# A change to a kernel

A Trainium2 kernel in raw Bass for eight cores. Each change is traced through the code before it is run; then its result is given, and at the end why.

## The inputs

From the reference program:

~~~python
kernel_name = 'mk_xattn_ffn_d2_seqx_r8_0dd54a'
~~~

The reference program's inputs, by name, type and shape, before any split over the cores:

~~~text
x: float32 [8, 256, 256]
ctx_2048: float32 [8, 64, 256]
L0_xattn_ln_w: float32 [256]
L0_xattn_ln_b: float32 [256]
L0_xattn_wq: float32 [2048, 256]
L0_xattn_wq_scale: float32 []
L0_xattn_q_in_scale: float32 [256]
L0_xattn_wqx: float32 [2048, 256]
L0_xattn_wqx_scale: float32 []
L0_xattn_qx_in_scale: float32 [256]
L0_xattn_wk: float32 [1024, 256]
L0_xattn_wk_scale: float32 []
L0_xattn_k_in_scale: float32 [256]
L0_xattn_wv: float32 [1024, 256]
L0_xattn_wv_scale: float32 []
L0_xattn_v_in_scale: float32 [256]
L0_xattn_w_kv_x: float32 [2048, 256]
L0_xattn_qln_w: float32 [128]
L0_xattn_qln_b: float32 [128]
L0_xattn_kln_w: float32 [128]
L0_xattn_kln_b: float32 [128]
L0_xattn_qxln_w: float32 [128]
L0_xattn_qxln_b: float32 [128]
L0_xattn_kxln_w: float32 [128]
L0_xattn_kxln_b: float32 [128]
L0_xattn_wproj: float32 [256, 4096]
L0_xattn_proj_w_scale: float32 []
L0_xattn_proj_in_scale: float32 []
L0_xattn_proj_smooth: float32 [4096]
L0_ffn_expert_bias: float32 [8]
L0_ffn_gate_w: float32 [8, 256]
L0_ffn_w1: float32 [8, 128, 256]
L0_ffn_w2: float32 [8, 256, 128]
L0_ffn_w3: float32 [8, 128, 256]
L0_ffn_sw1: float32 [128, 256]
L0_ffn_sw2: float32 [256, 128]
L0_ffn_sw3: float32 [128, 256]
L1_xattn_wq: float32 [256, 256]
L1_xattn_bq: float32 [256]
L1_xattn_wkv: float32 [512, 256]
L1_xattn_bkv: float32 [512]
L1_xattn_wp: float32 [256, 256]
L1_xattn_bp: float32 [256]
L1_ffn_select_weight: float32 [8, 256, 8]
L1_ffn_select_mean_diff: float32 [8, 256]
L1_ffn_imp_center: float32 [8]
L1_ffn_imp_slope: float32 [8]
L1_ffn_lora_update: float32 [8, 256, 8]
L1_ffn_lora_degen: float32 [8, 256, 8]
L1_ffn_bias_w: float32 [8, 256]
L1_ffn_debias_w: float32 [8, 256]
~~~

## The kernel

This version passes the check below. Parts that the changes do not touch are left out, as marked.

~~~python
import concourse.bass as bass
from concourse import mybir
from contextlib import ExitStack
import numpy as np
F32 = mybir.dt.float32
F32R = mybir.dt.float32r
BF16 = mybir.dt.bfloat16
F16 = mybir.dt.float16
U16 = mybir.dt.uint16
U32 = mybir.dt.uint32
ALU = mybir.AluOpType
ACT = mybir.ActivationFunctionType
AX = mybir.AxisListType
CORES = 8
B, S, SC, D, HD = 1, 256, 64, 256, 128
G, NH = 8, 16
KT = D // 128
TT = S // 128
NG = G * HD
EPS = 1e-5
FP8_MAX = 448.0
HEAD_SCALE = 1.0 / float(np.sqrt(HD))
Q_IN, QX_IN, K_IN, V_IN = range(4)
# ... lines 24 to 29 left out
        self.engine, self.semaphore, self.count = engine, semaphore, 0
    def tick(self, instruction):
        self.count += 1
        return instruction.then_inc(self.semaphore, 1)
    def settle(self):
        self.engine.wait_ge(self.semaphore, self.count)
# ... lines 36 to 38 left out
def keep_busy(nc, bank, ident, products):
    for _ in range(products):
        nc.tensor.matmul(bank[:, 0:128], ident[:], ident[:], start=True, stop=True)
def spread(column, shape):
    return column.unsqueeze(2).to_broadcast(shape)
class Programs:
    def __init__(self, sync, gpsimd, scalar, vector, tensor):
        self.sync, self.gpsimd, self.scalar, self.vector, self.tensor = sync, gpsimd, scalar, vector, tensor
def attention_layer0(nc, sem, sb, early_sb, ps, P, work, w_q, xs_parts, x, ctxT, x1, x1_ready, ident, minus_half,
                     kT_done, q_done, qT_ready):
    PROJECTED_LATER, CAT_SLOTS = 3, 4
    STEPS = range(-2, NH + PROJECTED_LATER)
    KINDS = (K_IN, Q_IN, QX_IN, V_IN)
    K_BANKS, CK_BANK, V_BANK, CV_BANKS = ((2, 3), (6, 7)), 4, 5, (5, 4)
    CHUNK = 512
    HALF_G = CHUNK // HD
    w_out = sb("w_out", [128, 2 * NH, D], BF16)
    params = sb("params", [128, PARAMS])
    vin = params[:, 0:KT * 6].rearrange("p (t n) -> p t n", t=KT)
# ... lines 58 to 60 left out
    in_scale = sb("in_scale", [128, 4, KT])
    in_affine = sb("in_affine", [128, 4, KT, 2])
# ... lines 63 to 68 left out
    xs_hi, xs_lo = xs_parts[:, 0], xs_parts[:, 1]
    k_rstd = sb("k_rstd", [128, 2, TT, HALF_G])
    k_shift = sb("k_shift", [128, 2, HALF_G])
    kx_var = sb("kx_var", [2 * SC, HALF_G])
    kx_rstd = sb("kx_rstd", [2 * SC, HALF_G])
    kx_shift = sb("kx_shift", [2 * SC, HALF_G])
    kxT = sb("kxT", [128, HALF_G, 2, SC])
    vx = sb("vx", [2 * SC, NG])
    q_stats = sb("q_stats", [128, TT, 4, 3])
# ... lines 78 to 80 left out
    p = sb("p", [128, 2, TT, S])
# ... lines 82 to 84 left out
    pT = sb("pT", [128, 2, TT, S])
    pxT = sb("pxT", [TT * SC, 2, S])
    y = sb("y", [128, 2, 2 * S], BF16)
    clipped = sb("clipped", [128, 2, 2 * S], F16)
    cat = sb("cat", [128, CAT_SLOTS, 2, S], F16)
    kT, v, qT = (work[:, i * G * S:(i + 1) * G * S] for i in range(3))
    q_work = work[:, 3 * G * S:3 * G * S + 3 * TT * 4 * HD].rearrange("p (a t n) -> p a t n", a=3, t=TT)
    q_raw, q_norm = q_work[:, 0:2], q_work[:, 2]
    kT = kT.rearrange("p (g s) -> p g s", g=G)
# ... lines 94 to 98 left out
    y_in = early_sb("y_in", [128, 4, KT * S], BF16)
    clipped_in = early_sb("clipped_in", [128, 2, KT * S], F16)
    xq = early_sb("xq", [128, 2, KT, S], F16)
    k_stats = early_sb("k_stats", [128, 2, TT, HALF_G, 3])
    k_var = early_sb("k_var", [128, 2, TT, HALF_G])
    k_norm = early_sb("k_norm", [128, TT, NG])
    kx_stats = early_sb("kx_stats", [2 * SC, HALF_G, 3])
    kx_norm = early_sb("kx_norm", [2 * SC, CHUNK])
    ps_q, ps_s = ps[:, 0:2], ps[:, 2:4]
    ps_pxT = ps[:, 4, 0:128]
# ... lines 109 to 115 stand in the diff
    (params_in, ctx_in, w_kx_in, w_vx_in, w_k0_in, w_k1_in, w_v0_in, w_v1_in, w_out_in, x_in, consts_ready,
     scales_ready, exp_warmed, blocks_zeroed) = semaphores(
# ... lines 118 to 125 stand in the diff
                                      "kT0_ready kT1_ready v_done v0_ready v1_ready")
    (kx_done, kx_var_ready, kx_rstd_ready, kx_shift_ready, kx_norm_ready, kxT_done, kxT_ready, vx_done,
     vx_ready) = semaphores("kx_done kx_var_ready kx_rstd_ready kx_shift_ready kx_norm_ready kxT_done kxT_ready "
                            "vx_done vx_ready")
    (q_raw_ready, q_var_ready, q_rstd_ready, q_shift_ready, q_norm0_ready, q_norm1_ready, qT_done) = semaphores(
        "q_raw_ready q_var_ready q_rstd_ready q_shift_ready q_norm0_ready q_norm1_ready qT_done")
    (scores_done, top_ready, exp_ready, p_ready, pT_done, pT_ready, pv_done, y_ready, cat_ready,
     out_done) = semaphores("scores_done top_ready exp_ready p_ready pT_done pT_ready pv_done y_ready cat_ready out_done")
    dve_order, pool_order = semaphores("dve_order pool_order")
    def head(i):
        return 0 <= i < NH
    def scored(step):
        return {-2: 0, -1: -1}.get(step, step + 1)
    def group_at(step, ahead):
        g, odd = divmod(step + ahead, 2)
        return g if not odd and 0 <= g < G else None
    def raws_done(g):
        return TT * g
    def sync(sp):
        sp.dma_start(x[:], P["x"][0].rearrange("(p t) d -> p t d", p=128)).then_inc(x_in, 16)
        sp.dma_start(params[:], P["params"]).then_inc(params_in, 16)
        sp.dma_start(ctxT[:].rearrange("p t a s -> p (t a s)"), P["ctxT"]).then_inc(ctx_in, 16)
        for which, loaded in enumerate((w_kx_in, w_vx_in)):
            for half in range(2):
                sp.dma_start(w_kvx[:, which, half].rearrange("p t n -> p (t n)"), P["w_kvx"][which, half]
                             ).then_inc(loaded, 16)
    def gpsimd(pool, beside):
        pool_ticks = Ticks(pool, pool_order)
        tick, settle = pool_ticks.tick, pool_ticks.settle
        def keys_or_values_in(which, half, loaded):
            nc.gpsimd.dma_start(w_kv[:, which, half].rearrange("p t n -> p (t n)"), P["w_kv"][which, half]
                                ).then_inc(loaded, 16)
        def queries_in(g):
            nc.gpsimd.dma_start(w_q[:, g].rearrange("p t n -> p (t n)"), P["w_q"][g]).then_inc(w_q_in[g], 16)
        def output_in():
            nc.gpsimd.dma_start(w_out[:].rearrange("p c n -> p (c n)"), P["w_out"]).then_inc(w_out_in, 16)
        def power(var, out, var_ready, value, ready):
            pool.wait_ge(var_ready, value)
            rows, columns = out.shape
            nc.gpsimd.tensor_tensor(out, var, minus_half[0:rows, 0:columns], ALU.pow).then_inc(ready, 1)
# ... lines 166 to 172 left out
        def queries_normalised(g):
            pool.wait_ge(q_shift_ready, g + 1)
            wait(pool, qT_done, 2 * g)
            for j in range(4):
                cols = slice(j * HD, (j + 1) * HD)
                last = nc.gpsimd.tensor_scalar(q_norm[:, 0, cols], q_raw[:, g % 2, 0, cols], q_rstd[:, 0, j:j + 1],
                                               q_shift[:, j:j + 1], ALU.mult, ALU.add)
            last.then_inc(q_norm0_ready, 1)
        nc.gpsimd.memset(minus_half[:], -0.5).then_inc(consts_ready, 1)
        tick(nc.gpsimd.memset(ident[:], 0.0))
        keys_or_values_in(0, 0, w_k0_in)
        settle()
        nc.gpsimd.affine_select(out=ident[:], in_=ident[:], compare_op=ALU.not_equal, fill=1.0, base=0,
# ... lines 186 to 189 left out
        power(mv[:, :, 1], rstd[:], x_var_ready, 1, x_rstd_ready)
# ... lines 191 to 198 left out
        power(kx_var[:], kx_rstd[:], kx_var_ready, 1, kx_rstd_ready)
        keys_power(1)
        for g in range(4, G):
            queries_in(g)
        for n in STEPS:
            if (g := group_at(n, 4)) is not None:
                queries_power(g)
            if (g := group_at(n, 4)) is not None:
                queries_normalised(g)
# ... lines 208 to 220 stand in the diff
        def context_normalised():
            act.wait_ge(kx_shift_ready, 1)
            act.wait_ge(kx_rstd_ready, 1)
            for j in range(HALF_G):
                cols = slice(j * HD, (j + 1) * HD)
                last = nc.scalar.activation(kx_norm[:, cols], ps_kx[:, cols], ACT.Identity, scale=kx_rstd[:, j:j + 1],
                                            bias=kx_shift[:, j:j + 1])
            last.then_inc(kx_norm_ready, 1)
        def context_values_out(c):
            act.wait_ge(vx_done, c + 1)
            nc.scalar.activation(vx[:, c * CHUNK:(c + 1) * CHUNK], ps[:, CV_BANKS[c]], ACT.Copy
                                 ).then_inc(vx_ready, 1)
        def keys_normalised(half):
            act.wait_ge(k_shift_ready, half + 1)
            for j in range(HALF_G):
                at = half * CHUNK + j * HD
                last = nc.scalar.activation(k_norm[:, 0, at:at + HD], ps[:, K_BANKS[half][0], j * HD:(j + 1) * HD],
                                            ACT.Identity, scale=k_rstd[:, half, 0, j:j + 1],
                                            bias=k_shift[:, half, j:j + 1])
            last.then_inc(k_norm0_ready, 1)
        def keys_out(half):
            act.wait_ge(kT_done, 2 * half + 1)
            first = half * HALF_G
            nc.scalar.activation(kT[:, first:first + 2].rearrange("p g s -> p (g s)"), ps[:, K_BANKS[half][0]],
                                 ACT.Identity, scale=vec[:, 2:3], bias=vec[:, 3:4]).then_inc(kT0_ready, 1)
        def values_out(half):
            act.wait_ge(v_done, 2 * half + 1)
            nc.scalar.activation(v[:, 0, half * CHUNK:(half + 1) * CHUNK], ps[:, V_BANK], ACT.Copy
                                 ).then_inc(v0_ready, 1)
        def first_queries_normalised():
            act.wait_ge(q_shift_ready, 1)
            for j in range(4):
                cols = slice(j * HD, (j + 1) * HD)
                last = nc.scalar.activation(q_norm[:, 0, cols], ps_q[:, 0, cols], ACT.Identity,
                                            scale=q_rstd[:, 0, j:j + 1], bias=q_shift[:, j:j + 1])
            last.then_inc(q_norm0_ready, 1)
        def first_queries_out():
            act.wait_ge(qT_done, 1)
            nc.scalar.activation(qT[:, 0, 0, :], ps_q[:, 0, :], ACT.Identity, scale=q_affine[:, 0, 0:1],
                                 bias=q_affine[:, 0, 1:2]).then_inc(qT_ready, 1)
        def queries_raw(g):
            for t in range(TT):
                act.wait_ge(q_done, TT * g + t + 1)
                wait(act, (q_norm0_ready, q_norm1_ready)[t], g - 1)
                nc.scalar.activation(q_raw[:, g % 2, t, :], ps_q[:, t, :], ACT.Copy).then_inc(q_raw_ready, 1)
        def queries_out(g):
            for kind in range(2):
                act.wait_ge(qT_done, 2 * g + kind + 1)
                wait(act, scores_done, TT * (2 * g - 2))
                nc.scalar.activation(qT[:, g % 2, kind, :], ps_q[:, kind, :], ACT.Identity,
                                     scale=q_affine[:, kind, 0:1], bias=q_affine[:, kind, 1:2]).then_inc(qT_ready, 1)
        def exponentials(i):
            s = i % 2
            wait(act, pT_done, i - 1)
            for t in range(TT):
                act.wait_ge(top_ready, TT * i + t + 1)
                nc.scalar.activation(p[:, s, t], ps_s[:, t, 0:S], ACT.Exp, bias=top[:, s, t, 0:1],
                                     accum_out=total[:, s, t, 0:1])
                nc.scalar.activation(px[:, s, t], ps_s[:, t, S:S + SC], ACT.Exp, bias=top[:, s, t, 1:2],
# ... lines 280 to 288 left out
        def over_smooth(i):
            act.wait_ge(pv_done, i + 1)
            wait(act, cat_ready, i - 1)
            for part in range(2):
                c = part * NH + i
                last = nc.scalar.activation(y[:, i % 2, part * S:(part + 1) * S], ps_o[i][:, part, :], ACT.Copy,
# ... lines 295 to 297 left out
        nc.scalar.activation(exp_warm[:], minus_half[:, 0:1], ACT.Exp).then_inc(exp_warmed, 1)
        act.wait_ge(affine_ready, 1)
        act.wait_ge(zT_done, 1)
        input_scaled(0)
        input_scaled(1)
        act.wait_ge(scales_ready, 1)
# ... lines 304 to 328 stand in the diff
            if n >= 0 and head(scored(n)):
                exponentials(scored(n))
            if n == 0:
                act.wait_ge(blocks_zeroed, 1)
            if n == NH - 1:
# ... lines 334 to 339 left out
    def vector(dve, beside):
        ticks = Ticks(dve, dve_order)
        tick, settle = ticks.tick, ticks.settle
        def input_parameters():
            for kind in range(4):
                tick(nc.vector.tensor_scalar(inv_in[:, kind, :], vin[:, :, 2 + kind], FP8_SHIFT, None, ALU.mult))
# ... lines 346 to 348 left out
            for i, kind in enumerate(KINDS):
                last = nc.vector.tensor_tensor(in_affine[:, kind], vin[:, :, 0:2],
                                               spread(inv_in[:, kind], [128, KT, 2]), ALU.mult)
            last.then_inc(affine_ready, 1)
        def parameters():
            for kind in range(4):
                tick(nc.vector.tensor_scalar(in_scale[:, kind, :], vin[:, :, 2 + kind], sca[:, kind:kind + 1], FP8_SHIFT,
# ... lines 356 to 360 left out
            for kind in range(2):
                tick(nc.vector.tensor_scalar(q_affine[:, kind, :], vec[:, 4 * kind:4 * kind + 2], HEAD_SCALE, None,
                                             ALU.mult))
            settle()
            nc.vector.tensor_copy(in_scale[:, 0, 0:1], in_scale[:, 0, 0:1]).then_inc(scales_ready, 1)
        def statistics(src):
# ... lines 367 to 372 left out
            nc.vector.tensor_scalar(mv[:, :, 1], mv[:, :, 1], 1.0 + EPS, EPS * EPS, ALU.mult, ALU.add
                                    ).then_inc(x_var_ready, 1)
        def normalised():
            dve.wait_ge(x_rstd_ready, 1)
            for t in range(TT):
                last = nc.vector.tensor_scalar(z[:, t, :], x[:, t, :], mv[:, t, 0:1], rstd[:, t:t + 1],
                                               ALU.subtract, ALU.mult)
            last.then_inc(z_ready, 1)
        def fp8_rounded(values, clipped, out):
            tick(nc.vector.tensor_scalar(clipped, values, FP8_TOP, -FP8_TOP, ALU.min, ALU.max))
# ... lines 383 to 388 stand in the diff
            fp8_rounded(y_in[:, i], clipped_in[:, i % 2], xq[:, i % 2].rearrange("p k s -> p (k s)")
# ... lines 390 to 395 stand in the diff
                    in1=xs_hi[:, KINDS[i], kt, :].bitcast(F32), op0=ALU.mult, op1=ALU.subtract)
            last.then_inc(xs_ready, 1)
        def pair_statistics(stats, src):
            tick(nc.vector.bn_stats(stats.rearrange("p a n -> p (a n)"), src.rearrange("p (a f) -> p f a", a=2)))
# ... lines 400 to 410 stand in the diff
            dve.wait_ge(k_rstd_ready, half + 1)
            nc.vector.scalar_tensor_tensor(out=k_shift[:, half], in0=k_stats[:, half, 0, :, 1], scalar=-1.0,
                                           in1=k_rstd[:, half, 0], op0=ALU.mult, op1=ALU.mult
                                           ).then_inc(k_shift_ready, 1)
        def keys_normalised(half):
            for j in range(HALF_G):
                at = half * CHUNK + j * HD
                last = nc.vector.tensor_scalar(k_norm[:, 1, at:at + HD], ps[:, K_BANKS[half][1], j * HD:(j + 1) * HD],
                                               k_stats[:, half, 1, j, 1:2], k_rstd[:, half, 1, j:j + 1], ALU.subtract,
                                               ALU.mult)
            last.then_inc(k_norm1_ready, 1)
        def keys_out(half):
            dve.wait_ge(kT_done, 2 * half + 2)
            first = half * HALF_G + 2
            nc.vector.tensor_scalar(kT[:, first:first + 2].rearrange("p g s -> p (g s)"), ps[:, K_BANKS[half][1]],
                                    vec[:, 2:3], vec[:, 3:4], ALU.mult, ALU.add).then_inc(kT1_ready, 1)
        def values_out(half):
            dve.wait_ge(v_done, 2 * half + 2)
            nc.vector.tensor_copy(v[:, 1, half * CHUNK:(half + 1) * CHUNK], ps[:, V_BANK]).then_inc(v1_ready, 1)
        def context_statistics():
            dve.wait_ge(kx_done, 1)
            for j in range(0, HALF_G, 2):
                pair_statistics(kx_stats[:, j:j + 2], ps_kx[:, j * HD:(j + 2) * HD])
            variances(kx_var[:], kx_stats[:, :, 2], kx_var_ready)
        def context_shifts():
            dve.wait_ge(kx_rstd_ready, 1)
            nc.vector.scalar_tensor_tensor(out=kx_shift[:], in0=kx_stats[:, :, 1], scalar=-1.0, in1=kx_rstd[:],
                                           op0=ALU.mult, op1=ALU.mult).then_inc(kx_shift_ready, 1)
        def context_keys_out():
# ... lines 440 to 450 stand in the diff
                last = nc.vector.tensor_scalar(q_norm[:, 1, cols], ps_q[:, 1, cols], q_stats[:, 1, j, 1:2],
                                               q_rstd[:, 1, j:j + 1], ALU.subtract, ALU.mult)
            last.then_inc(q_norm1_ready, 1)
        def first_queries_out():
            dve.wait_ge(qT_done, 2)
            nc.vector.tensor_scalar(qT[:, 0, 1, :], ps_q[:, 1, :], q_affine[:, 1, 0:1], q_affine[:, 1, 1:2], ALU.mult,
                                    ALU.add).then_inc(qT_ready, 1)
        def query_statistics(g):
            for t in range(TT):
                dve.wait_ge(q_raw_ready, raws_done(g - 1) + t + 1)
                wait(dve, q_norm1_ready, g)
                for j in range(0, 4, 2):
                    pair_statistics(q_stats[:, t, j:j + 2], q_raw[:, g % 2, t, j * HD:(j + 2) * HD])
        def query_variances():
            variances(q_var[:], q_stats[:, :, :, 2], q_var_ready)
        def query_shifts(g):
            dve.wait_ge(q_rstd_ready, g + 1)
            wait(dve, q_norm0_ready, g)
            nc.vector.scalar_tensor_tensor(out=q_shift[:], in0=q_stats[:, 0, :, 1], scalar=-1.0, in1=q_rstd[:, 0, :],
                                           op0=ALU.mult, op1=ALU.mult).then_inc(q_shift_ready, 1)
        def queries_normalised(g):
            wait(dve, qT_done, 2 * g)
            for j in range(4):
                cols = slice(j * HD, (j + 1) * HD)
                last = nc.vector.tensor_scalar(q_norm[:, 1, cols], q_raw[:, g % 2, 1, cols], q_stats[:, 1, j, 1:2],
                                               q_rstd[:, 1, j:j + 1], ALU.subtract, ALU.mult)
            last.then_inc(q_norm1_ready, 1)
        def tops(i):
            s = i % 2
            for t in range(TT):
                dve.wait_ge(scores_done, TT * i + t + 1)
                nc.vector.tensor_reduce(top[:, s, t, 0:1], ps_s[:, t, 0:S], AX.X, ALU.max, negate=True)
                nc.vector.tensor_reduce(top[:, s, t, 1:2], ps_s[:, t, S:S + SC], AX.X, ALU.max, negate=True
# ... lines 484 to 499 left out
        def result(t):
            dve.wait_ge(out_done, NH)
            nc.vector.scalar_tensor_tensor(out=x1[:, t], in0=ps_out[:, t], scalar=out_scale[:, 0:1], in1=x[:, t],
                                           op0=ALU.mult, op1=ALU.add).then_inc(x1_ready, 1)
        dve.wait_ge(x_in, 16)
        statistics(x)
        dve.wait_ge(params_in, 16)
# ... lines 507 to 546 stand in the diff
                queries_normalised(1)
            if head(n - 2):
                output_rounded(n - 2)
            if (g := group_at(n, 5)) is not None:
                query_statistics(g)
            if n >= 0 and head(scored(n)):
                probabilities(scored(n))
            if (g := group_at(n, 4)) is not None and g != 1:
                query_shifts(g)
                queries_normalised(g)
            beside(n)
        return result
# ... lines 559 to 569 stand in the diff
            rows = slice(t * 128, (t + 1) * 128)
            for kt in range(KT):
                for n, part in enumerate((xs_hi, xs_lo)):
                    last = nc.tensor.matmul(out, part[:, kind, kt, rows], w[:, kt], start=kt + n == 0,
                                            stop=kt + n == KT)
            if done:
                last.then_inc(done, 1)
        def context_keys():
            pe.wait_ge(ctx_in, 16)
            pe.wait_ge(w_kx_in, 32)
            for kt in range(KT):
                for c in range(2):
                    last = nc.tensor.matmul(ps[c * SC:(c + 1) * SC, CK_BANK], ctxT[:, kt, 0],
                                            w_kvx[:, 0, c, kt], start=kt == 0, stop=kt == KT - 1,
                                            skip_group_check=True)
            last.then_inc(kx_done, 1)
        def context_keys_transposed():
            pe.wait_ge(kx_norm_ready, 1)
            for j in range(HALF_G):
                last = nc.tensor.transpose(ps[:, CK_BANK, j * 2 * SC:(j + 1) * 2 * SC],
                                           kx_norm[:, j * HD:(j + 1) * HD], ident[:])
            last.then_inc(kxT_done, 1)
        def context_values(c):
            pe.wait_ge((v1_ready, kxT_ready)[c], (2, 1)[c])
            pe.wait_ge(w_vx_in, 32)
            for kt in range(KT):
                last = nc.tensor.matmul(ps[:, CV_BANKS[c]], ctxT[:, kt].rearrange("p a s -> p (a s)"),
                                        w_kvx[:, 1, c, kt], start=kt == 0, stop=kt == KT - 1)
            last.then_inc(vx_done, 1)
        def keys(half):
            pe.wait_ge((w_k0_in, w_k1_in)[half], 16)
            pe.wait_ge(xs_ready, KINDS.index(K_IN) + 1)
            for t in range(TT):
                linear(ps[:, K_BANKS[half][t]], K_IN, t, w_kv[:, 0, half], k_done)
        def keys_transposed(half):
            pe.wait_ge(k_norm0_ready, half + 1)
            pe.wait_ge(k_norm1_ready, half + 1)
            for i in range(2):
# ... lines 608 to 612 left out
                last.then_inc(kT_done, 1)
        def values(t, half):
            pe.wait_ge((w_v0_in, w_v1_in)[half], 16)
            pe.wait_ge(xs_ready, KINDS.index(V_IN) + 1)
            if t:
                pe.wait_ge(v0_ready, half + 1)
            elif half:
                pe.wait_ge(v1_ready, half)
            linear(ps[:, V_BANK], V_IN, t, w_kv[:, 1, half], v_done)
        def queries(g):
            pe.wait_ge(w_q_in[g], 16)
            wait(pe, q_raw_ready, raws_done(g - 1))
            wait(pe, qT_ready, 2 if g == 1 else 2 * g - 2)
            places = [(n, t) for t in range(TT) for n in range(2)]
            for n, t in places if g else sorted(places):
                kind, cols = (Q_IN, QX_IN)[n], slice(n * 2 * HD, (n + 1) * 2 * HD)
                pe.wait_ge(xs_ready, KINDS.index(kind) + 1)
                linear(ps_q[:, t, cols], kind, t, w_q[:, g, :, cols], q_done if n else None)
# ... lines 631 to 642 left out
        def scores(i):
            g, s = divmod(i, 2)
            pe.wait_ge(qT_ready, 2 * g + 2)
            if i == 0:
                for ready in (kT0_ready, kT1_ready):
                    pe.wait_ge(ready, 1)
                pe.wait_ge(kxT_ready, 1)
            for t in range(TT):
# ... lines 651 to 653 left out
                nc.tensor.matmul(ps_s[:, t, S:S + SC], qT[:, g % 2, 1, rows], kxT[:, g % HALF_G, g // HALF_G], start=True, stop=True
                                 ).then_inc(scores_done, 1)
        def probabilities_transposed(i):
            s = i % 2
            wait(pe, pT_ready, i)
            if i == 0:
                pe.wait_ge(vx_ready, 2)
            for t in range(TT):
                pe.wait_ge(p_ready, TT * i + t + 1)
                rows = slice(t * 128, (t + 1) * 128)
                for k in range(TT):
                    nc.tensor.transpose(ps_pT[:, k, rows], p[:, s, t, k * 128:(k + 1) * 128], ident[:])
            nc.tensor.transpose(ps_pxT, px[:, s].rearrange("p t s -> p (t s)"), ident[:]).then_inc(pT_done, 1)
        def values_weighted(i):
            g, s = divmod(i, 2)
            cols = slice(g * HD, (g + 1) * HD)
# ... lines 670 to 672 left out
            if i == 0:
                for ready in (v0_ready, v1_ready, kT0_ready, kT1_ready):
# ... lines 675 to 678 left out
        def projected(i):
            pe.wait_ge(cat_ready, i + 1)
            if i == 0:
                pe.wait_ge(w_out_in, 16)
            for part in range(2):
                for t in range(TT):
                    last = nc.tensor.matmul(ps_out[:, t, :], cat[:, i % CAT_SLOTS, part, t * 128:(t + 1) * 128],
                                            w_out[:, part * NH + i, :], start=i + part + t == 0,
# ... lines 687 to 711 stand in the diff
                probabilities_transposed(n)
                values_weighted(n - 1)
                values_weighted(n)
            else:
                if head(n - 1) and n < NH:
                    values_weighted(n - 1)
                if head(n):
                    probabilities_transposed(n)
            if head(n - PROJECTED_LATER):
# ... lines 721 to 727 stand in the diff
def row_tile_layers(nc, sem, sb, ps, P, work, w_q, xs_parts, ctx2T, x1, x1_ready, ident, minus_half, freed, freed_at,
                    queries_done, queries_done_at, queries_left, queries_left_at, out, out_stored):
    E, HID = 8, 128
    NE = E + 1
    UNITS = TT * NE
# ... lines 733 to 751 left out
    p, pT = (work[:, i * TT * H * SC:(i + 1) * TT * H * SC] for i in range(2))
    p = p.rearrange("p (t n) -> p t n", t=TT)
    pT = pT.rearrange("p (t j s) -> p t j s", t=TT, j=PAIRS)
    z, x2, centered, rows, twice, kept, x2_biased, scaled, zT, rowsT = (
        work[:, 2 * TT * H * SC + i * TT * D:2 * TT * H * SC + (i + 1) * TT * D] for i in range(10))
# ... lines 757 to 768 left out
    up = sb("up", [128, NE, KT, 2 * HID])
# ... lines 770 to 782 left out
    half = sb("half", [128, TT, NE])
# ... lines 784 to 806 left out
    values = sb("values", [128, D])
# ... lines 808 to 842 left out
    def semaphores(prefix, names):
        return [sem(prefix + name) for name in names.split()]
    (moe_in, a1_in, f1_in, consts_ready, masks_made, w_whole_ready, diag_ready, own_ready, kk_done, kk_ready, vv_done,
     wT_done, wT_ready, scales_done, wp_scale_ready, bq_over_ready, k_blocks_ready, v_blocks_ready,
     late_order) = semaphores(
        "late_", "moe_in a1_in f1_in consts_ready masks_made w_whole_ready diag_ready own_ready kk_done kk_ready vv_done "
        "wT_done wT_ready scales_done wp_scale_ready bq_over_ready k_blocks_ready v_blocks_ready order")
    (m_var_ready, m_rstd_ready, z_ready, zT_done, zT_ready, logits_done, m_exp_ready, chosen_ready, up_high_in,
     up_low_ready, zT_high_ready, zT_low_ready, up_done, th_ready,
     h_ready, hT_done, hT_ready, down_done, x2_ready) = semaphores(
# ... lines 853 to 855 left out
    (a_var_ready, a_rstd_ready, whole_ready, wholeT_done, xT_ready, q_done, qT_ready, scores_done, shifted_ready,
     a_exp_ready, pT_done, pT_ready, o_done, o_whole_ready, oT_done, oqT_ready, out_done, biased_ready,
     x3_ready) = semaphores(
        "a1_", "var_ready rstd_ready whole_ready wholeT_done xT_ready q_done qT_ready scores_done shifted_ready "
        "exp_ready pT_done pT_ready o_done o_whole_ready oT_done oqT_ready out_done biased_ready x3_ready")
    (f_var_ready, f_rstd_ready, rows_ready, rowsT_done, rowsT_ready, zz_ready, dots_done, norm_ready, sq_ready,
     arg_ready, f_exp_ready, f_chosen_ready, cT_done, cT_ready, back_done, twice_ready, result_ready) = semaphores(
# ... lines 863 to 876 left out
    def sync(sp):
# ... lines 878 to 893 left out
        for t in range(TT):
            sp.wait_ge(result_ready, t + 1)
            sp.dma_start(out.rearrange("(p t) d -> p t d", p=128)[:, t], scaled[:, t]).then_inc(out_stored, 16)
        sp.wait_ge(out_stored, 16 * TT)
    def gpsimd(pool):
# ... lines 899 to 931 left out
        def biased(t):
            pool.wait_ge(x2_ready, t + 1)
            pool.wait_ge(a1_in, A1_IN)
            nc.gpsimd.tensor_tensor(x2_biased[:, t], x2[:, t], bp_rows[:], ALU.add).then_inc(biased_ready, 1)
        def twice_kept(t):
            pool.wait_ge(rows_ready, t + 1)
            nc.gpsimd.tensor_tensor(twice[:, t], x3[:, t], rows[:, t], ALU.add).then_inc(twice_ready, 1)
# ... lines 939 to 945 left out
        def up_highs():
            pool.wait_ge(queries_done, TT * UP_HIGH_GROUPS)
            nc.gpsimd.dma_start(all_up_high, P["up"]).then_inc(up_high_in, 16)
# ... lines 949 to 961 left out
    def scalar(act):
# ... lines 963 to 966 left out
        def keys_out():
            act.wait_ge(kk_done, 1)
            act.wait_ge(a1_in, A1_IN)
            for ot in range(OT):
                last = nc.scalar.activation(keysT[:, ot], ps[:, KK_BANK, ot * SC:(ot + 1) * SC], ACT.Identity,
                                            bias=bk[:, ot:ot + 1])
            last.then_inc(kk_ready, 1)
# ... lines 974 to 976 left out
        def rows_out(t):
            act.wait_ge(zT_done, t + 1)
# ... lines 979 to 1002 left out
        def queries_out(t):
            act.wait_ge(q_done, t + 1)
# ... lines 1005 to 1007 left out
            last.then_inc(qT_ready, 1)
# ... lines 1009 to 1033 left out
        def chosen_out():
            act.wait_ge(cT_done, 1)
            nc.scalar.activation(chosenT[:], ps[0:BACK, TURN_BANKS[0], 0:S], ACT.Copy).then_inc(cT_ready, 1)
# ... lines 1037 to 1077 left out
    def vector(dve):
        ticks = Ticks(dve, late_order)
        tick, settle = ticks.tick, ticks.settle
# ... lines 1081 to 1133 left out
        def variance_ready(layer, t, ready):
            settle()
            nc.vector.tensor_scalar(mv[:, layer, t, 1:2], mv[:, layer, t, 1:2], EPS, None, ALU.add).then_inc(ready, 1)
# ... lines 1137 to 1144 left out
        def experts_statistics(t):
            dve.wait_ge(x1_ready, t + 1)
# ... lines 1147 to 1187 left out
        def experts_added(t):
            dve.wait_ge(down_done, NE * (t + 1))
            nc.vector.tensor_tensor(x2[:, t], ps[:, SUM_BANKS[t], 0:D], x1[:, t], ALU.add).then_inc(x2_ready, 1)
# ... lines 1191 to 1240 left out
        def attention_added(t):
            dve.wait_ge(biased_ready, t + 1)
            settle()
            nc.vector.tensor_tensor(x3[:, t], scaled[:, t], x2_biased[:, t], ALU.add).then_inc(x3_ready, 1)
# ... lines 1245 to 1373 left out
    def tensor(pe):
# ... lines 1375 to 1400 left out
        def scales_along_rows():
            pe.wait_ge(diag_ready, 1)
            pe.wait_ge(consts_ready, 8)
            pe.wait_ge(x1_ready, TT)
# ... lines 1405 to 1410 left out
        def rows_transposed(t):
            pe.wait_ge(z_ready, t + 1)
# ... lines 1413 to 1434 left out
        def hidden_transposed(u):
            pe.wait_ge(h_ready, u + 1)
            wait(pe, hT_ready, u)
            nc.tensor.transpose(ps[:, HT_BANK, 0:128], h[:, u % 2], ident[:]).then_inc(hT_done, 1)
# ... lines 1439 to 1451 left out
        def queries(t):
            pe.wait_ge(xT_ready, t + 1)
            pe.wait_ge(bq_over_ready, 1)
            for ot in range(OT):
                cols = slice(ot * 128, (ot + 1) * 128)
                into = ps[:, CHAIN_BANKS[t], cols]
                for kt in range(KT):
                    nc.tensor.matmul(into, wT[:, 0, kt, cols], xT[:, t, kt], start=kt == 0, stop=False)
                last = nc.tensor.matmul(into, bq_over[:, cols], inv_row[:, t], start=False, stop=True)
            last.then_inc(q_done, 1)
        def scores(t, ot):
            pe.wait_ge(qT_ready, t + 1)
# ... lines 1464 to 1585 left out
def megakernel(nc, P, out):
    sem = nc.alloc_semaphore
    out_stored = sem("out_stored")
    with nc.cleanup_on_exit(), ExitStack() as kept:
        def kept_sb(name, shape, dt=F32):
            return kept.enter_context(nc.sbuf_tensor(name, shape, dt))
        x, x1 = kept_sb("x", [128, TT, D]), kept_sb("x1", [128, TT, D])
        ctxT = kept_sb("ctxT", [128, KT, 2, SC])
        ident = kept_sb("ident", [128, 128])
        minus_half = kept_sb("minus_half", [128, TT * G])
        work = kept_sb("work", [128, 3 * G * S + 3 * TT * 4 * HD])
        ps = kept.enter_context(nc.psum_tensor("ps", [128, 8, 512], F32))
        w_q = kept_sb("w_q", [128, G, KT, 4 * HD], F32R)
        xs_parts = kept_sb("xs_parts", [128, 2, 4, KT, S], F32R)
        x1_ready, kT_done, q_done, qT_ready = (
            sem(name) for name in ("x1_ready", "a0_kT_done", "a0_q_done", "a0_qT_ready"))
        with ExitStack() as early:
            def sb(name, shape, dt=F32):
                return kept.enter_context(nc.sbuf_tensor("a0_" + name, shape, dt))
            def early_sb(name, shape, dt=F32):
                return early.enter_context(nc.sbuf_tensor("a0_" + name, shape, dt))
            attention0 = attention_layer0(nc, sem, sb, early_sb, ps, P, work, w_q, xs_parts, x, ctxT, x1, x1_ready, ident,
                                          minus_half, kT_done, q_done, qT_ready)
        def late_sb(name, shape, dt=F32):
            return kept.enter_context(nc.sbuf_tensor("late_" + name, shape, dt))
        late = row_tile_layers(nc, sem, late_sb, ps, P, work, w_q, xs_parts, ctxT, x1, x1_ready, ident, minus_half, kT_done,
                               2 * TT, q_done, TT * G, qT_ready, 2 * G, out[0], out_stored)
        block = kept.enter_context(nc.Block())
        @block.sync
        def _(sp):
            attention0.sync(sp)
            late.sync(sp)
        @block.gpsimd
        def _(pool):
            beside, layers = late.gpsimd(pool)
            attention0.gpsimd(pool, beside)
            layers()
        @block.scalar
        def _(act):
            beside, layers = late.scalar(act)
# ... lines 1626 to 1628 left out
        def _(dve):
            beside, layers = late.vector(dve)
# ... lines 1631 to 1633 left out
        def _(pe):
            beside, layers = late.tensor(pe)
            attention0.tensor(pe, beside)
            layers()
def kernel(**inputs):
# ... lines 1639 to 1690 left out
    P = {name[3:]: nc.dram_tensor(name, a.shape, F32, kind="ExternalInput").ap() for name, a in cores[0].items()}
# ... lines 1692 to 1695 left out
~~~

## The check

Each version is built for the chip and then run in the instruction-level simulator with its race detector on. The run must end, and the outputs must be finite and agree with the reference within bounds. A version can fail by a data race, a semaphore race, a deadlock, NaN or inf, wrong values, a read of memory that it has not written, or a refusal by the build. The simulator fills memory that was never written with NaN and refuses most reads of bytes that still belong to an earlier tile.

## Change 1, to the kernel above

~~~diff
--- before.py
+++ after.py
@@ -109,7 +109,7 @@
     ps_pT = ps[:, 5].rearrange("p (k s) -> p k s", k=TT)
     ps_o = [ps[:, b].rearrange("p (i s) -> p i s", i=2) for b in (*[6] * (NH - 1), 2)]
     ps_out = ps[:, 7].rearrange("p (t d) -> p t d", t=TT)
-    ps_zT = ps[:, 5].rearrange("p (k s) -> p k s", k=KT)
+    ps_zT = [ps[:, b, 0:S] for b in (5, 6)]
     ps_kx = ps[0:2 * SC, CK_BANK]
     def semaphores(names):
         return [sem("a0_" + name) for name in names.split()]
@@ -118,8 +118,8 @@
         "params_in ctx_in w_kx_in w_vx_in w_k0_in w_k1_in w_v0_in w_v1_in w_out_in x_in consts_ready scales_ready "
         "exp_warmed blocks_zeroed")
     w_q_in = [sem(f"a0_w_q{g}_in") for g in range(G)]
-    (x_var_ready, x_rstd_ready, z_ready, zT_done, affine_ready, y_in_ready, xq_ready, xs_hi_ready,
-     xs_ready) = semaphores("x_var_ready x_rstd_ready z_ready zT_done affine_ready y_in_ready xq_ready xs_hi_ready "
+    (x_var_ready, x_rstd_ready, z_ready, zT_done, affine_ready, y_in_ready, y_half_ready, xq_ready, xs_hi_ready,
+     xs_ready) = semaphores("x_var_ready x_rstd_ready z_ready zT_done affine_ready y_in_ready y_half_ready xq_ready xs_hi_ready "
                             "xs_ready")
     (k_done, k_var_ready, k_rstd_ready, k_shift_ready, k_norm0_ready, k_norm1_ready, kT0_ready, kT1_ready, v_done,
      v0_ready, v1_ready) = semaphores("k_done k_var_ready k_rstd_ready k_shift_ready k_norm0_ready k_norm1_ready "
@@ -208,13 +208,15 @@
             beside(n)
     def scalar(act, beside):
         def input_scaled(i):
-            for kt in range(KT):
-                last = nc.scalar.activation(y_in[:, i, kt * S:(kt + 1) * S], ps_zT[:, kt, :], ACT.Identity,
+            for kt in range(KT if i else 1):
+                if kt:
+                    act.wait_ge(y_half_ready, 1)
+                last = nc.scalar.activation(y_in[:, i, kt * S:(kt + 1) * S], ps_zT[kt], ACT.Identity,
                                             scale=in_affine[:, KINDS[i], kt, 0:1], bias=in_affine[:, KINDS[i], kt, 1:2])
             last.then_inc(y_in_ready, 1)
         def input_high(i):
             act.wait_ge(xq_ready, i + 1)
-            for kt in range(KT):
+            for kt in range(KT if i else 1):
                 last = nc.scalar.activation(xs_hi[:, KINDS[i], kt, :], xq[:, i % 2, kt, :], ACT.Copy,
                                             scale=in_scale[:, KINDS[i], kt:kt + 1])
             last.then_inc(xs_hi_ready, 1)
@@ -304,25 +306,27 @@
         input_high(0)
         input_scaled(2)
         input_high(1)
+        input_high(2)
         input_scaled(3)
-        input_high(2)
         input_high(3)
         keys_normalised(0)
-        keys_out(0)
         values_out(0)
         first_queries_normalised()
+        keys_out(0)
         context_normalised()
         first_queries_out()
         values_out(1)
         for n in STEPS:
             if n == -2:
                 exponentials(0)
+                keys_normalised(1)
                 queries_raw(1)
-                keys_normalised(1)
-                for c in range(2):
-                    context_values_out(c)
                 keys_out(1)
-            if (g := group_at(n, 5)) is not None:
+                context_values_out(0)
+            if n == -1:
+                queries_raw(2)
+                context_values_out(1)
+            if (g := group_at(n, 5)) is not None and n >= 0:
                 queries_raw(g)
             if g := group_at(n, 2):
                 queries_out(g)
@@ -383,6 +387,18 @@
             settle()
             return nc.vector.tensor_scalar(out.bitcast(U16), clipped.bitcast(U16), FP8_TIES, FP8_TIES, ALU.add,
                                            ALU.subtract)
+        def first_input_scaled():
+            dve.wait_ge(affine_ready, 1)
+            dve.wait_ge(zT_done, 1)
+            kind, kt = KINDS[0], 1
+            nc.vector.tensor_scalar(y_in[:, 0, kt * S:(kt + 1) * S], ps_zT[kt], in_affine[:, kind, kt, 0:1],
+                                    in_affine[:, kind, kt, 1:2], ALU.mult, ALU.add).then_inc(y_half_ready, 1)
+            dve.wait_ge(y_half_ready, 1)
+        def first_input_high():
+            dve.wait_ge(xq_ready, 1)
+            kind, kt = KINDS[0], 1
+            tick(nc.vector.tensor_scalar(xs_hi[:, kind, kt, :], xq[:, 0, kt, :], in_scale[:, kind, kt:kt + 1], None,
+                                         ALU.mult))
         def input_rounded(i):
             dve.wait_ge(y_in_ready, i + 1)
             wait(dve, xs_ready, i - 1)
@@ -390,6 +406,8 @@
                         ).then_inc(xq_ready, 1)
         def input_low(i):
             dve.wait_ge(xs_hi_ready, i + 1)
+            if i == 0:
+                settle()
             for kt in range(KT):
                 last = nc.vector.scalar_tensor_tensor(
                     out=xs_lo[:, KINDS[i], kt, :], in0=xq[:, i % 2, kt, :], scalar=in_scale[:, KINDS[i], kt:kt + 1],
@@ -400,11 +418,11 @@
         def variances(var, stats, ready):
             settle()
             nc.vector.tensor_scalar(var, stats, 1.0 / HD, EPS, ALU.mult, ALU.add).then_inc(ready, 1)
-        def key_statistics(half):
-            for t in range(TT):
-                dve.wait_ge(k_done, 2 * half + t + 1)
-                for j in range(0, HALF_G, 2):
-                    pair_statistics(k_stats[:, half, t, j:j + 2], ps[:, K_BANKS[half][t], j * HD:(j + 2) * HD])
+        def key_statistics(half, t):
+            dve.wait_ge(k_done, 2 * half + t + 1)
+            for j in range(0, HALF_G, 2):
+                pair_statistics(k_stats[:, half, t, j:j + 2], ps[:, K_BANKS[half][t], j * HD:(j + 2) * HD])
+        def key_variances(half):
             variances(k_var[:, half].rearrange("p t g -> p (t g)"),
                       k_stats[:, half].rearrange("p t g n -> p (t g) n")[:, :, 2], k_var_ready)
         def key_shifts(half):
@@ -440,11 +458,10 @@
             dve.wait_ge(kxT_done, 1)
             nc.vector.tensor_scalar(kxT[:].rearrange("p g a s -> p (g a s)"), ps[:, CK_BANK], vec[:, 6:7], vec[:, 7:8],
                                     ALU.mult, ALU.add).then_inc(kxT_ready, 1)
-        def first_query_statistics():
-            for t in range(TT):
-                dve.wait_ge(q_done, t + 1)
-                for j in range(0, 4, 2):
-                    pair_statistics(q_stats[:, t, j:j + 2], ps_q[:, t, j * HD:(j + 2) * HD])
+        def first_query_statistics(t):
+            dve.wait_ge(q_done, t + 1)
+            for j in range(0, 4, 2):
+                pair_statistics(q_stats[:, t, j:j + 2], ps_q[:, t, j * HD:(j + 2) * HD])
         def first_queries_normalised():
             for j in range(4):
                 cols = slice(j * HD, (j + 1) * HD)
@@ -507,40 +524,47 @@
         input_parameters()
         normalised()
         parameters()
+        first_input_scaled()
         input_rounded(0)
+        first_input_high()
         input_rounded(1)
         input_low(0)
         input_rounded(2)
         input_low(1)
+        key_statistics(0, 0)
         input_low(2)
         input_rounded(3)
-        key_statistics(0)
-        first_query_statistics()
+        key_statistics(0, 1)
+        key_variances(0)
+        first_query_statistics(0)
+        input_low(3)
+        key_shifts(0)
+        first_query_statistics(1)
         query_variances()
-        key_shifts(0)
+        keys_normalised(0)
         context_statistics()
-        keys_normalised(0)
-        input_low(3)
         query_shifts(0)
         first_queries_normalised()
+        context_shifts()
         keys_out(0)
-        context_shifts()
+        values_out(0)
         first_queries_out()
-        values_out(0)
         context_keys_out()
-        key_statistics(1)
-        values_out(1)
-        key_shifts(1)
-        keys_normalised(1)
+        for t in range(TT):
+            key_statistics(1, t)
+        key_variances(1)
         for n in STEPS:
             if head(scored(n)):
                 tops(scored(n))
             if (g := group_at(n, 4)) is not None and g != 1:
                 query_variances()
             if n == -2:
+                key_shifts(1)
                 probabilities(0)
+                keys_normalised(1)
                 query_statistics(1)
                 query_variances()
+                values_out(1)
                 keys_out(1)
             if n == -1:
                 query_shifts(1)
@@ -559,11 +583,11 @@
     def tensor(pe, beside):
         def rows_transposed():
             pe.wait_ge(consts_ready, 2)
-            keep_busy(nc, ps[:, 0], ident, 18)
+            keep_busy(nc, ps[:, 0], ident, 11)
             pe.wait_ge(z_ready, 1)
             for t in range(TT):
                 for kt in range(KT):
-                    last = nc.tensor.transpose(ps_zT[:, kt, t * 128:(t + 1) * 128], z[:, t, kt * 128:(kt + 1) * 128],
+                    last = nc.tensor.transpose(ps_zT[kt][:, t * 128:(t + 1) * 128], z[:, t, kt * 128:(kt + 1) * 128],
                                                ident[:])
             last.then_inc(zT_done, 1)
         def linear(out, kind, t, w, done):
@@ -687,25 +711,26 @@
                                             stop=i == NH - 1 and part == 1, skip_group_check=True)
             last.then_inc(out_done, 1)
         rows_transposed()
-        keep_busy(nc, ps[:, 0], ident, 28)
+        keep_busy(nc, ps[:, 0], ident, 13)
         keys(0)
         queries(0)
         context_keys()
+        values(0, 0)
         keys(1)
-        values(0, 0)
         keys_transposed(0)
         values(1, 0)
         queries_transposed(0)
         context_keys_transposed()
         values(0, 1)
-        values(1, 1)
         for n in STEPS:
             if n == -2:
                 scores(0)
                 queries(1)
-                for c in range(2):
-                    context_values(c)
+                values(1, 1)
                 keys_transposed(1)
+                context_values(0)
+                queries(2)
+                context_values(1)
             if n >= 0 and head(scored(n)):
                 scores(scored(n))
             if n == NH - 1:
@@ -721,7 +746,7 @@
                 projected(n - PROJECTED_LATER)
             if g := group_at(n, 3):
                 queries_transposed(g)
-            if (g := group_at(n, 6)) is not None:
+            if (g := group_at(n, 6)) is not None and n >= 0:
                 queries(g)
             beside(n)
     return Programs(sync=sync, gpsimd=gpsimd, scalar=scalar, vector=vector, tensor=tensor)
~~~

### Trace

1. The diff, hunk by hunk.
 - `ps_zT` becomes two half banks, 5 and 6, instead of one bank 5.
 - Semaphore `y_half_ready` is added.
 - ACT `input_scaled(0)` and its `input_high` do only kt=0 when i=0.
 - ACT order: `input_high(2)` goes before `input_scaled(3)`; `keys_out(0)` goes after `first_queries_normalised`; in n=-2, `keys_normalised(1)` comes first and only `context_values_out(0)` stays; n=-1 does `queries_raw(2)` and `context_values_out(1)`.
 - DVE gains `first_input_scaled`, `first_input_high` and a `settle()` in `input_low(0)`.
 - Key and first-query statistics are split by t, and the DVE order changes.
 - PE: shorter `keep_busy`, zT into two banks, `values(0, 0)` before `keys(1)`, `values(1, 1)` and `queries(2)` inside n=-2, and a guard `n >= 0` on the later `queries(g)`.

2. New operands. `first_input_scaled` reads PSUM fp32 with two fp32 pointer scalars and writes bf16 to SBUF, with one PSUM tensor input. `first_input_high` reads f16 and one pointer and writes F32R; `xs_lo`, also F32R, is already a DVE output. `in_scale` for kind 2 is covered by the `settle()` that closes `parameters`. `in_affine` is covered by `dve.wait_ge(affine_ready, 1)`. All are legal.

3. Does bank 6 collide? zT is written by PE into 5 and 6 under `zT_done`. DVE reads bank 6 while ACT reads bank 5, and the Trainium skill's PSUM page says different banks run clean. ACT then reads bank 5 for input 1. It reaches bank 6 only after `act.wait_ge(y_half_ready, 1)`, so the DVE read is complete. Inputs 2 and 3 are read by ACT alone.

4. Does `keys(1)` overwrite bank 6 before `input_scaled(3)` has read it? Its own waits are only its weights and `xs_ready` 1. Ahead of it on PE now stands `values(0, 0)`, which waits `xs_ready` ≥ index of V_IN + 1 = 4. The fourth increment is in `input_low(3)`, behind `xs_hi_ready` 4, `xq_ready` 4 and `y_in_ready` 4, hence behind ACT's last read of both banks. The same wait protects bank 5, which is V_BANK. The move of `values(0, 0)` is what closes this.

5. Input 0. `y_in_ready` = 1 now covers only kt=0. Is the kt=1 half of `y_in` ready for `input_rounded(0)`? DVE waits its own `y_half_ready` 1 at the end of `first_input_scaled`, so both halves are present. `xs_hi` kt=0 is from ACT under `xs_hi_ready` 1; kt=1 is ticked by DVE. `input_low(0)` waits the first and settles the second before reading `xs_hi`, and its increment of `xs_ready` carries both to PE.

6. `xq` slots. `input_rounded(2)` rewrites slot 0 and waits `xs_ready` 1. That follows `input_low(0)`, thus ACT's kt=0 read and the settled DVE kt=1 read. `input_rounded(3)` waits `xs_ready` 2, after `input_low(1)`. The slots hold.

7. Front-end cycles. ACT `input_high(2)` needs `xq_ready` 3, which needs `y_in_ready` 3, already given by `input_scaled(2)`. DVE `key_statistics(0, 0)` before `input_low(2)` needs `k_done` 1; PE `keys(0)` needs only `xs_ready` 1 and its weights. `first_query_statistics(0)` needs `q_done` 1. For group 0 the places are (0,0),(0,1),(1,0),(1,1), needing `xs_ready` 3, given by `input_low(2)`. At `q_done` 1 bank 0 holds both halves, while PE's remaining write is to bank 1. Nothing waits on `input_low(3)`.

8. `key_shifts(0)` now precedes `query_variances`. It waits `k_rstd_ready` 1, which the Pool gives from `k_var_ready` 1, already incremented by `key_variances(0)`. Pool's own first-power order is in lines left out; a queries-first order there would block. The printed part shows only that kx and `keys_power(1)` come later.

9. Middle section. PE: `values(0,0)`, `keys(1)`, `keys_transposed(0)`, `values(1,0)` (`v0_ready` 1). ACT: `keys_normalised(0)`, `values_out(0)` (`v_done` 1), `first_queries_normalised`, `keys_out(0)`. No ACT wait needs a later ACT item: `q_shift_ready` 1 comes from DVE after `context_statistics`, and `kx_done` precedes `values(0,0)` on PE. DVE `context_shifts` precedes `keys_out(0)`. `values_out(0)` on DVE needs `v_done` 2, available after ACT's `values_out(0)`. `first_queries_out` needs `qT_done` 2, available after ACT's and DVE's normalisations. `values(0, 1)` waits `v1_ready` 1. ACT `values_out(1)` waits `v_done` 3. All are satisfied.

10. Step n=-2.
 - PE `scores(0)` needs `qT_ready` 2, kT and kxT, all given before the loops. `values(1, 1)` waits `v0_ready` 2, given by ACT before its loop.
 - DVE: `tops(0)`, `key_shifts(1)`, `probabilities(0)`, `keys_normalised(1)`, `query_statistics(1)`, then `values_out(1)` (`v_done` 4), `keys_out(1)` (`kT_done` 4).
 - ACT: exponentials, `keys_normalised(1)` (`k_shift_ready` 2), `queries_raw(1)`, `keys_out(1)`, `context_values_out(0)`.
 - PE `context_values(0)` waits `v1_ready` 2 and writes bank 5; `queries(2)` waits `q_raw_ready` 2. No cycle appears.

11. Step n=-1. The old `queries(2)` came from `group_at(-2, 6)` = 2, and the old `queries_raw(2)` from `group_at(-1, 5)` = 2. The guards remove exactly those, so neither is doubled or lost, and `q_done` keeps its order. `context_values(1)` writes bank 4 after `kxT_ready`. `probabilities_transposed(0)` reuses banks 4 and 5 only after `pe.wait_ge(vx_ready, 2)`, which holds until ACT's read at n=-1.

12. Freed early buffers. Reuse is keyed on `kT_done` 4. `keys_transposed(1)` waits `k_norm0_ready` 2 and `k_norm1_ready` 2, with every input stage and `context_keys_transposed` earlier on PE. `k_stats`, `k_norm`, `kx_norm`, `xq` and `y_in` are all past their last reads. What the late layers' `beside` does in the first steps is left out.

13. Weighing. No fault follows from the printed lines. The riskiest new access is bank 6 as zT under `keys(1)`, closed by `pe.wait_ge(xs_ready, KINDS.index(V_IN) + 1)` in the preceding `values(0, 0)`. Arithmetic differs only by one DVE rounding for half of one input. Residual doubt lies in the unseen Pool order and `beside`. The forecast is a pass.

Verdict before the run: it passes the check (chance of passing: 84 in 100).

### Result

The version failed with a data race.

~~~text
RaceCondition: Single-core race (core 0)
WRITE(late_gate_w) without proper synchronization with prior op WRITE(a0_w_kvx) that updates a0_w_vx_in to 16, but this WRITE only waited on a0_w_vx_in >= 0. Both are SDMA packets (numbered per (queue, engine) ring, over the whole run, in the order their producers registered them): prior is packets on HWDGE queue of SP (qSPDynamicHW) engines 0,1,2,3,4,5,6,7,8,9,10,11,12,13,14,15 (#5 on engine 0); current is packets on HWDGE queue of SP (qSPDynamicHW) engines 0,1,2,3,4,5,6,7,8,9,10,11,12,13,14,15 (#7 on engine 0): same ring (engine 0), but no packet from #5 up to (not including) #7 carries DMB  [cut]
Prior Instruction I-57 :  SP DMACopy out=[dt.float32@a0_w_kvx_set+2048:[[4096, 128], [1, 1024]]] in=[dt.float32@in_w_kvx_set+262144:[[1024, 128], [1, 1024]]] queue=qSPDynamicHW mode=Copy oob_is_err=True cce_op=AluOpType.bypass single_packet=False ant_dge_precooked=True  update:S[a0_w_vx_in]+=16
Current Instruction I-60 :  SP DMACopy wait:S[a0_kT_done]>=4 out=[dt.float32@late_gate_w_set:[[16, 128], [8, 2], [1, 8]]] in=[dt.float32@in_gate_w_set:[[8, 128], [1024, 2], [1, 8]]] queue=qSPDynamicHW mode=Copy oob_is_err=True cce_op=AluOpType.bypass single_packet=False ant_dge_precooked=True  update:S[late_moe_in]+=16
~~~

## Why change 1 failed

Another version passed the same check. Against the failing version:

~~~diff
--- before.py
+++ after.py
@@ -45,7 +45,7 @@
     def __init__(self, sync, gpsimd, scalar, vector, tensor):
         self.sync, self.gpsimd, self.scalar, self.vector, self.tensor = sync, gpsimd, scalar, vector, tensor
 def attention_layer0(nc, sem, sb, early_sb, ps, P, work, w_q, xs_parts, x, ctxT, x1, x1_ready, ident, minus_half,
-                     kT_done, q_done, qT_ready):
+                     vx_done, q_done, qT_ready):
     PROJECTED_LATER, CAT_SLOTS = 3, 4
     STEPS = range(-2, NH + PROJECTED_LATER)
     KINDS = (K_IN, Q_IN, QX_IN, V_IN)
@@ -121,12 +121,12 @@
     (x_var_ready, x_rstd_ready, z_ready, zT_done, affine_ready, y_in_ready, y_half_ready, xq_ready, xs_hi_ready,
      xs_ready) = semaphores("x_var_ready x_rstd_ready z_ready zT_done affine_ready y_in_ready y_half_ready xq_ready xs_hi_ready "
                             "xs_ready")
-    (k_done, k_var_ready, k_rstd_ready, k_shift_ready, k_norm0_ready, k_norm1_ready, kT0_ready, kT1_ready, v_done,
-     v0_ready, v1_ready) = semaphores("k_done k_var_ready k_rstd_ready k_shift_ready k_norm0_ready k_norm1_ready "
+    (k_done, k_var_ready, k_rstd_ready, k_shift_ready, k_norm0_ready, k_norm1_ready, kT_done, kT0_ready, kT1_ready, v_done,
+     v0_ready, v1_ready) = semaphores("k_done k_var_ready k_rstd_ready k_shift_ready k_norm0_ready k_norm1_ready kT_done "
                                       "kT0_ready kT1_ready v_done v0_ready v1_ready")
-    (kx_done, kx_var_ready, kx_rstd_ready, kx_shift_ready, kx_norm_ready, kxT_done, kxT_ready, vx_done,
+    (kx_done, kx_var_ready, kx_rstd_ready, kx_shift_ready, kx_norm_ready, kxT_done, kxT_ready,
      vx_ready) = semaphores("kx_done kx_var_ready kx_rstd_ready kx_shift_ready kx_norm_ready kxT_done kxT_ready "
-                            "vx_done vx_ready")
+                            "vx_ready")
     (q_raw_ready, q_var_ready, q_rstd_ready, q_shift_ready, q_norm0_ready, q_norm1_ready, qT_done) = semaphores(
         "q_raw_ready q_var_ready q_rstd_ready q_shift_ready q_norm0_ready q_norm1_ready qT_done")
     (scores_done, top_ready, exp_ready, p_ready, pT_done, pT_ready, pv_done, y_ready, cat_ready,
@@ -1622,19 +1622,19 @@
         ps = kept.enter_context(nc.psum_tensor("ps", [128, 8, 512], F32))
         w_q = kept_sb("w_q", [128, G, KT, 4 * HD], F32R)
         xs_parts = kept_sb("xs_parts", [128, 2, 4, KT, S], F32R)
-        x1_ready, kT_done, q_done, qT_ready = (
-            sem(name) for name in ("x1_ready", "a0_kT_done", "a0_q_done", "a0_qT_ready"))
+        x1_ready, vx_done, q_done, qT_ready = (
+            sem(name) for name in ("x1_ready", "a0_vx_done", "a0_q_done", "a0_qT_ready"))
         with ExitStack() as early:
             def sb(name, shape, dt=F32):
                 return kept.enter_context(nc.sbuf_tensor("a0_" + name, shape, dt))
             def early_sb(name, shape, dt=F32):
                 return early.enter_context(nc.sbuf_tensor("a0_" + name, shape, dt))
             attention0 = attention_layer0(nc, sem, sb, early_sb, ps, P, work, w_q, xs_parts, x, ctxT, x1, x1_ready, ident,
-                                          minus_half, kT_done, q_done, qT_ready)
+                                          minus_half, vx_done, q_done, qT_ready)
         def late_sb(name, shape, dt=F32):
             return kept.enter_context(nc.sbuf_tensor("late_" + name, shape, dt))
-        late = row_tile_layers(nc, sem, late_sb, ps, P, work, w_q, xs_parts, ctxT, x1, x1_ready, ident, minus_half, kT_done,
-                               2 * TT, q_done, TT * G, qT_ready, 2 * G, out[0], out_stored)
+        late = row_tile_layers(nc, sem, late_sb, ps, P, work, w_q, xs_parts, ctxT, x1, x1_ready, ident, minus_half, vx_done,
+                               2, q_done, TT * G, qT_ready, 2 * G, out[0], out_stored)
         block = kept.enter_context(nc.Block())
         @block.sync
         def _(sp):
~~~

SP's late load of `late_gate_w` was guarded, as the message prints, only by `wait:S[a0_kT_done]>=4`, and it lands on bytes of `a0_w_kvx`. The printed call passes `kT_done, 2 * TT` as `freed, freed_at`, so 4 is that threshold.

Before the change, PE ran both `context_values(c)` ahead of `keys_transposed(1)`, whose increments bring `kT_done` to 4. Each `context_values` does `pe.wait_ge(w_vx_in, 32)` and then reads `w_kvx`. So 4 implied that both value loads had landed and that PE had finished reading them.

Change 1 puts `keys_transposed(1)` before `context_values(0)`, `queries(2)` and `context_values(1)`. Now 4 implies neither, and the checker finds the wait on `a0_w_vx_in` at `>= 0` between I-57 and I-60.

The repair passes `vx_done, 2`. The second increment sits on the last matmul of `context_values(1)`, after both `w_vx_in` waits and both reads, and after `keys_transposed(1)` on the same queue. The skill says matmuls complete in program order, so this cures the fault.

A chip would be exposed (not run): DMA writes have no order between them without a completion wait, even on one ring. Moreover, the late load can overwrite weights that `context_values` has still to read.

The trace in hindsight. Step 12 went wrong. It says "Reuse is keyed on `kT_done` 4" and finds the early buffers "past their last reads", but its list (`k_stats`, `k_norm`, `kx_norm`, `xq`, `y_in`) never includes `w_kvx`. It checked what comes before `keys_transposed(1)` and did not ask which reads the change had moved after it.

Step 10 had the new PE order in hand: `keys_transposed(1)` is listed in the diff before `context_values(0)`. That function reads `w_kvx[:, 1, c, kt]` behind `pe.wait_ge(w_vx_in, 32)`, so both the read and the wait fell outside what `kT_done` 4 proves. The printed call with `kT_done, 2 * TT` and the parameter names `freed, freed_at` showed that this count releases memory to the late layers.

Step 13 therefore named bank 6 as the riskiest access, when the moved release was. The bank 6 argument itself stands: `values(0, 0)` waits for `xs_ready` 4 before `keys(1)`. That same wait makes step 7's "Nothing waits on `input_low(3)`" too broad: it holds only for the items ahead of `input_low(3)` on DVE. Step 1's "`keys_normalised(1)` comes first" is loose too, since ACT still runs `exponentials(0)` before it, as step 10 lists. Neither slip bears on the fault.

To carry over. When work is moved past the instruction whose semaphore count releases memory for reuse, list every read and every DMA-completion wait that now comes after that count. Each buffer it frees needs its last use and its load to be implied by the count.
